# A change to a kernel

A Trainium2 kernel in raw Bass for eight cores. Each change is traced through the code before it is run; then its result is given, and at the end why.

## The inputs

From the reference program:

~~~python
kernel_name = 'mk_seq_preln_d1_jaxref_2048_e87a02'
def setup_inputs(seed: int = 0):
    np.random.seed(seed)
    _w = jnp.asarray
    def _L0_attn_setup():
        import jax, jax.numpy as jnp
        import numpy as np
        H, DH, DR = (16, 128, 64)
        DN = DH - DR
        EPS = 1e-06
        def rmsnorm(x, w):
            return x * jax.lax.rsqrt(jnp.mean(x * x, axis=-1, keepdims=True) + EPS) * w
        def apply_rope(x, f):
            B, S, Hh, dr = x.shape
            xp = x.reshape(B, S, Hh, dr // 2, 2)
            x0, x1 = (xp[..., 0], xp[..., 1])
            cos, sin = (f[..., 0], f[..., 1])
            r0 = x0 * cos - x1 * sin
            r1 = x0 * sin + x1 * cos
            return jnp.stack([r0, r1], axis=-1).reshape(B, S, Hh, dr)
        key = jax.random.key(seed)
        ks = jax.random.split(key, 6)
        B, S, D, DL = (2, 2048, 2048, 512)
        x = jax.random.normal(ks[0], (B, S, D), jnp.float32)
        pos = jnp.arange(S, dtype=jnp.float32)[:, None]
        inv = 1.0 / 10000.0 ** (jnp.arange(0, DR, 2, dtype=jnp.float32) / DR)
        theta = pos * inv
        freqs = jnp.stack([jnp.cos(theta), jnp.sin(theta)], axis=-1)
        sc = lambda k, sh: jax.random.normal(k, sh, jnp.float32) * 0.02
        wq_w = sc(ks[1], (H * DH, D))
        wq_b = jnp.zeros((H * DH,), jnp.float32)
        wkv_a_w = sc(ks[2], (DL, D))
        wkv_b_w = sc(ks[3], (2 * H * DH, DL))
        norm_w = jnp.ones((DL,), jnp.float32)
        out_w = sc(ks[4], (D, H * DH))
        out_b = jnp.zeros((D,), jnp.float32)
        return dict(x=x, freqs=freqs, wq_w=wq_w, wq_b=wq_b, wkv_a_w=wkv_a_w, wkv_b_w=wkv_b_w, norm_w=norm_w, out_w=out_w, out_b=out_b)
    _L0_attn_in = _L0_attn_setup()
    def _L0_ffn_setup():
        import jax, jax.numpy as jnp
        import numpy as np
        B, S, H, I = (1, 64, 2048, 6144)
        def _quantized_matmul(x, w, scale):
            wq = w.astype(jnp.float8_e4m3fn).astype(x.dtype)
            y = jnp.einsum('bsi,io->bso', x, wq)
            return y * scale
        key = jax.random.key(seed)
        ks = jax.random.split(key, 7)
        return {'x': jax.random.normal(ks[0], (B, S, H), dtype=jnp.float32), 'gate_w': jax.random.normal(ks[1], (H, I), dtype=jnp.float32) * 0.02, 'up_w': jax.random.normal(ks[2], (H, I), dtype=jnp.float32) * 0.02, 'down_w': jax.random.normal(ks[3], (I, H), dtype=jnp.float32) * 0.02, 'gate_scale': jax.random.uniform(ks[4], (I,), dtype=jnp.float32, minval=0.5, maxval=1.5), 'up_scale': jax.random.uniform(ks[5], (I,), dtype=jnp.float32, minval=0.5, maxval=1.5), 'down_scale': jax.random.uniform(ks[6], (H,), dtype=jnp.float32, minval=0.5, maxval=1.5)}
    _L0_ffn_in = _L0_ffn_setup()
    _d = {
        "L0_attn_x": _L0_attn_in["x"],
        "L0_attn_freqs": _L0_attn_in["freqs"],
        "L0_attn_wq_w": _L0_attn_in["wq_w"],
        "L0_attn_wq_b": _L0_attn_in["wq_b"],
        "L0_attn_wkv_a_w": _L0_attn_in["wkv_a_w"],
        "L0_attn_wkv_b_w": _L0_attn_in["wkv_b_w"],
        "L0_attn_norm_w": _L0_attn_in["norm_w"],
        "L0_attn_out_w": _L0_attn_in["out_w"],
        "L0_attn_out_b": _L0_attn_in["out_b"],
        "L0_ffn_gate_w": _L0_ffn_in["gate_w"],
        "L0_ffn_up_w": _L0_ffn_in["up_w"],
        "L0_ffn_down_w": _L0_ffn_in["down_w"],
        "L0_ffn_gate_scale": _L0_ffn_in["gate_scale"],
        "L0_ffn_up_scale": _L0_ffn_in["up_scale"],
        "L0_ffn_down_scale": _L0_ffn_in["down_scale"],
    }
    _x0 = _d["L0_attn_x"]
    _d["L0_attn_x"] = jax.random.normal(jax.random.fold_in(jax.random.key(seed), 1), (4, 2048, 2048), dtype=_x0.dtype)
    del _x0
    return _d
~~~

## The kernel

This version passes the check below. Parts that the changes do not touch are left out, as marked.

~~~python
import numpy as np
import ml_dtypes
import contextlib
import concourse.bass as bass
import concourse.mybir as mybir
from concourse.bass_utils import run_bass_kernel_spmd
from concourse.alu_op_type import AluOpType as Op
F32 = mybir.dt.float32
BF16 = mybir.dt.bfloat16
FP8 = mybir.dt.float8e4
I32 = mybir.dt.int32
AFT = mybir.ActivationFunctionType
AX = mybir.AxisListType
bfd = ml_dtypes.bfloat16
SS = 1.0 / float(np.sqrt(128.0))
SQRT_MAGIC = 0x1FBD1DF5
VW = 130
def head_plan(h):
    jobs = []
    if h < 15:
        n = h + 1
        v = [(("V", h // 4 + 1, 4 * (h % 4) + i), 4) for i in range(4)] if h < 12 else []
        jobs = [(("K", n, 0), 4), (("Q", n, 0), 16), (("K", n, 1), 4), (("K", n, 2), 4), (("Q", n, 1), 16),
                (("K", n, 3), 4), (("N", n), 3)]
        jobs += v[0:1] + [(("X", n), 1)] + v[1:2] + [(("Y", n), 1)] + v[2:]
    steps = [[] for _ in range(12)]
    ends = [[] for _ in range(12)]
    total = sum(u for _, u in jobs)
    done = 0
    s = 0
    for job, u in jobs:
        at = 0
        while at < u:
            quota = -(-(s + 1) * total // 12)
            take = min(u - at, quota - done)
            if take <= 0:
                s += 1
                continue
            steps[s].append((job, at, take))
            at += take
            done += take
        ends[s].append(job)
    if h > 0:
        steps[1].insert(0, (("O", h - 1, 1), 0, 4))
        ends[1].insert(0, ("O", h - 1, 1))
    steps[5].insert(0, (("O", h, 0), 0, 4))
    ends[5].insert(0, ("O", h, 0))
    return steps, ends
def first_plan():
    jobs = [("Q", 0, 0), ("Q", 0, 1), ("K", 0, 0), ("K", 0, 1), ("V", 0, 0), ("K", 0, 2), ("K", 0, 3), ("V", 0, 1),
            ("N", 0), ("V", 0, 2), ("V", 0, 3), ("X", 0), ("V", 0, 4), ("V", 0, 5), ("Y", 0)]
    return jobs + [("V", 0, tt) for tt in range(6, 16)]
UNITS = {"Q": 16, "K": 4, "V": 4, "N": 3, "X": 1, "Y": 1, "O": 4}
KIND_COUNT = {
    "T": lambda n, half: 2 * n + half + 1,
    "Q": lambda h, qb: 2 * h + qb + 1,
    "K": lambda h, tb: 4 * h + tb + 1,
    "V": lambda g, tt: 16 * g + tt + 1,
    "N": lambda h: h + 1,
    "X": lambda h: h + 1,
    "Y": lambda h: h + 1,
    "O": lambda h, qb: 2 * h + qb + 1,
}
def count(job):
    return KIND_COUNT[job[0]](*job[1:])
def build_nc():
    nc = bass.Bass("TRN2", target_bir_lowering=False)
    def din(name, shape, dt=F32):
        return nc.dram_tensor(name, shape, dt, kind="ExternalInput")
    xq_d = din("xq", [1024, 2048])
    xo_d = din("xo", [1024, 2048])
    wkva_d = din("wkva", [4, 128, 2048])
# ... lines 73 to 76 left out
    gu_d = din("gu", [48, 128, 4096])
    dn_d = din("dn", [4, 128, 48 * 512])
# ... lines 79 to 84 left out
    out_d = nc.dram_tensor("out", [1024, 2048], F32, kind="ExternalOutput")
    res_d = nc.dram_tensor("res_scr", [1024, 2048], F32, kind="Internal")
    es = contextlib.ExitStack()
    sem = lambda n: es.enter_context(nc.semaphore(n))
    A = bass.AP
    place = [16512]
    def at(name, cols, dt, offset):
        return nc.alloc_sbuf_tensor_at(name, [128, cols], dt, offset=offset)
    def take(nbytes):
        place[0] += nbytes
        return place[0] - nbytes
# ... lines 96 to 114 left out
    XQT = at("XQT", 16384, BF16, o_xqt)
    OT = at("OT", 16384, BF16, o_ot)
    LATT = at("LATT", 8192, BF16, o_latt)
    VB = [at("VBa", 8320, BF16, o_vb0), at("VBb", 8320, BF16, o_vb1)]
    KB = [at("KBa", 2048, BF16, o_kb), at("KBb", 2048, BF16, o_kb + 4096)]
    QB = [at("QBa", 1024, BF16, o_qb), at("QBb", 1024, BF16, o_qb + 2048)]
    WQ = [at(f"WQ{i}", 2048, BF16, o_wq + 4096 * i) for i in range(3)]
    WK = [at(f"WK{i}", 512, BF16, o_wk + 1024 * i) for i in range(2)]
    WV = [at(f"WV{i}", 2048, BF16, o_wv + 4096 * i) for i in range(2)]
    KSQ = at("KSQ", 2048, BF16, o_ksq)
    QSQ = at("QSQ", 1024, BF16, o_qsq)
    ON = [at("ONa", 512, BF16, o_on), at("ONb", 512, BF16, o_on + 1024)]
    P = [at(f"P{i}", 1024, BF16, o_p + 2048 * i) for i in range(4)]
    X = [at(f"X{i}", 2048, F32, o_ot + 8192 * i) for i in range(4)]
    XOT = [at("XOTa", 8192, BF16, o_vb0), at("XOTb", 8192, BF16, o_vb1)]
    WKVA = [at(f"WKVA{i}", 2048, BF16, o_wolo + 4096 * i) for i in range(4)]
    LATU = at("LATU", 2048, F32, o_wolo + 16384)
    LSQ = at("LSQ", 2048, BF16, o_wolo + 24576)
    RS = at("RS", 512, F32, o_wolo + 28672)
    XH = [at(f"XH{i}", 2048, BF16, o_ksq + 4096 * i) for i in range(4)]
    WO = ([at(f"WO{i}", 2048, BF16, o_wolo + 4096 * i) for i in range(8)]
          + [at(f"WO{8 + i}", 2048, BF16, o_vb0 + 4096 * i) for i in range(4)]
          + [at(f"WO{12 + i}", 2048, BF16, o_latt + 4096 * i) for i in range(4)])
    RES = [at("RES0", 2048, F32, o_wq), at("RES1", 2048, F32, o_wq + 8192), at("RES2", 2048, F32, o_kb),
# ... lines 139 to 141 left out
    W8 = [at(f"W8{i}", 4096, FP8, o_vb1 + 4096 * i) for i in range(4)]
    FUSE = at("FUSE", 49152, BF16, o_ot)
    SIL = [at(f"SIL{i}", 512, BF16, o_qb + 1024 * i) for i in range(3)]
    WD = [at("WDa", 24576, FP8, o_kb), at("WDb", 24576, FP8, o_xqt)]
    RB = [at(f"RB{i}", 512, F32, o_ksq + 2048 * i) for i in range(4)]
    OB = [at(f"OB{i}", 512, F32, o_ksq + 8192 + 2048 * i) for i in range(3)]
    OUTB = at("OUTB", 2048, F32, o_bc)
    DSC = at("DSC", 2048, F32, o_bc)
    CF = at("CF", 256, F32, o_cf)
    CB = at("CB", 512, BF16, o_cb)
    IDF, WQB, NORMW, GSC, USC = CF[:, 0:128], CF[:, 128:144], CF[:, 144:148], CF[:, 148:196], CF[:, 196:244]
    IDB, ONES, MASK = CB[:, 0:128], CB[:, 128:256], A(CB, 256, [[512, 128], [128, 2], [1, 128]])
    so = [o_small]
    def small(name, cols, dt=F32):
        so[0] += 32 * (-(-cols * 4 // 32))
        return at(name, cols, dt, so[0] - 32 * (-(-cols * 4 // 32)))
# ... lines 158 to 160 left out
    WROPE = small("WROPE", 16)
    WQBG = small("WQBG", 16)
    EPSC = small("EPSC", 2)
    BNS = [small("BNSa", 24), small("BNSb", 24)]
    MV = [small(f"MV{i}", 2) for i in range(4)]
    SD = [small("SDa", 1), small("SDb", 1)]
    RSTD = small("RSTD", 8)
    NM = small("NM", 2)
    M2 = small("M2", 1)
    DG = small("DG", 2)
    ONEF = small("ONEF", 128)
    NBS = small("NBS", 2)
    XX = small("XX", 1)
    Y0 = small("Y0", 1)
    YR = small("YR", 1)
    YT = small("YT", 1)
    NEGB = small("NEGB", 2)
    RL = small("RL", 4)
    PS = es.enter_context(nc.psum_tensor("PS", [128, 4096], F32))
    def bank(i, lo=0, hi=512):
        return PS[:, i * 512 + lo:i * 512 + hi]
    def bankb(i):
        return PS[:, i * 512:(i + 1) * 512].bitcast(BF16)
# ... lines 184 to 192 left out
    d_wo = [sem(f"d_wo{i}") for i in range(4)]
    d_r = [sem(f"d_r{i}") for i in range(4)]
    d_spill = [sem(f"d_spill{i}") for i in range(4)]
    d_gu = [sem(f"d_gu{i}") for i in range(4)]
    d_dn = [sem(f"d_dn{i}") for i in range(2)]
# ... lines 198 to 202 left out
    v_var = sem("v_var")
    v_xh = sem("v_xh")
    v_latt = sem("v_latt")
    v_q = sem("v_q")
    v_ksq = sem("v_ksq")
    v_qsq = sem("v_qsq")
    v_n = sem("v_n")
    v_x = sem("v_x")
    v_y = sem("v_y")
    v_v = sem("v_v")
# ... lines 213 to 215 left out
    v_add = sem("v_add")
# ... lines 217 to 219 left out
    s_t = sem("s_t")
# ... lines 221 to 223 left out
    s_k = sem("s_k")
    s_o = sem("s_o")
    s_exp = sem("s_exp")
    s_silu = sem("s_silu")
    g_res = sem("g_res")
    t_rope = sem("t_rope")
    t_t = sem("t_t")
    t_lat = sem("t_lat")
    t_ss = sem("t_ss")
    t_q = sem("t_q")
    t_k = sem("t_k")
    t_n = sem("t_n")
    t_x = sem("t_x")
    t_y = sem("t_y")
    t_v = sem("t_v")
    t_o = sem("t_o")
    t_s = sem("t_s")
    t_av = sem("t_av")
    t_p = sem("t_p")
    t_g = sem("t_g")
    t_u = sem("t_u")
    t_d = sem("t_d")
    ENDED = {"T": t_t, "Q": t_q, "K": t_k, "N": t_n, "X": t_x, "Y": t_y, "V": t_v, "O": t_o}
    EVICTED = {"T": s_t, "Q": v_q, "K": s_k, "N": v_n, "X": v_x, "Y": v_y, "V": v_v, "O": s_o}
    PLAN = [head_plan(h) for h in range(16)]
    order = [("T", n, half) for n in range(16) for half in range(2)] + first_plan()
    for h in range(16):
        for st in PLAN[h][0]:
            order += [job for job, lo, _ in st if lo == 0]
    order += [("O", 15, 1)]
    order += [("T", 16 + t, half) for t in range(8) for half in range(2)]
    RING = {job: i for i, job in enumerate(order)}
    def ring(job):
        return 6 + RING[job] % 2
    def ring_prev(job):
        return order[RING[job] - 2] if RING[job] >= 2 else None
    def step(gs):
        h, s = divmod(gs, 12)
        qb, j = (0, s) if s < 4 else (1, s - 4)
        off = max(0, j - 4 * qb) * 128
        return h, s, qb, j, off
    def masked(s):
        return s < 4 or s >= 8
    def mask_count(gs):
        h, s = divmod(gs, 12)
        return 8 * h + (s + 1 if s < 4 else s - 3)
    def p_ap(gs, lo, n):
        return A(P[gs % 4], lo, [[1024, 128], [512, 2], [1, n]])
    def ffn_order():
        return [(2 * g + k, qb) for g in range(24) for qb in range(2) for k in range(2)]
    FFN = ffn_order()
    FIDX = {x: i for i, x in enumerate(FFN)}
    def sync_prog(e):
        e.dma_start(out=CB[:, :], in_=cb_d.ap()[:, :]).then_inc(d_idb, 16)
        for n in range(4):
            e.dma_start(out=X[n][:, :], in_=xq_d.ap()[n * 128:(n + 1) * 128, :]).then_inc(d_x[n], 16)
        e.dma_start(out=CF[:, :], in_=cf_d.ap()[:, :]).then_inc(d_const, 16)
        e.dma_start(out=C2s[0:64, :], in_=c2_d.ap()[:, :]).then_inc(d_const, 16)
        e.dma_start(out=M2s[0:64, :], in_=m2_d.ap()[:, :]).then_inc(d_const, 16)
        for n in range(4, 16):
            src = xq_d if n < 8 else xo_d
            e.wait_ge(v_xh, n - 3)
            e.dma_start(out=X[n % 4][:, :], in_=src.ap()[(n % 8) * 128:(n % 8 + 1) * 128, :]).then_inc(d_x[n % 4], 16)
        e.dma_start(out=OUTB[:, :], in_=A(outb_d, 0, [[0, 128], [1, 2048]])).then_inc(d_outb, 16)
        for t in range(8):
            if t < 2:
                e.wait_ge(t_q, count(("Q", 15, 1)))
                e.wait_ge(t_k, count(("K", 15, 3)))
            elif t < 4:
                e.wait_ge(t_av, 192)
                e.wait_ge(t_o, 32)
            else:
                e.wait_ge(d_spill[t % 4], 16 * (t // 4))
                e.wait_ge(v_xh, 16 + t - 3)
            e.dma_start(out=RES[t % 4][:, :], in_=xq_d.ap()[t * 128:(t + 1) * 128, :]).then_inc(d_r[t % 4], 16)
            if t >= 2:
                e.wait_ge(v_add, 4 * (t - 1))
                e.dma_start(out=res_d.ap()[(t - 2) * 128:(t - 1) * 128, :],
                            in_=RES[(t - 2) % 4][:, :]).then_inc(d_spill[(t - 2) % 4], 16)
        for t in range(6, 8):
            e.wait_ge(v_add, 4 * (t + 1))
            e.dma_start(out=res_d.ap()[t * 128:(t + 1) * 128, :],
                        in_=RES[t % 4][:, :]).then_inc(d_spill[t % 4], 16)
        for i in range(4):
            e.wait_ge(d_spill[i], 32)
        e.wait_ge(v_xh, 24)
        e.dma_start(out=DSC[:, :], in_=A(dsc_d, 0, [[0, 128], [1, 2048]])).then_inc(d_dsc, 16)
        for m in range(32):
# ... lines 312 to 314 left out
            else:
                e.wait_ge(t_t, 48)
            e.dma_start(out=RB[m % 4][:, :],
                        in_=res_d.ap()[t * 128:(t + 1) * 128, db * 512:(db + 1) * 512]).then_inc(d_rb[m % 4], 16)
            if m >= 3:
                q = m - 3
# ... lines 321 to 326 left out
                        in_=OB[q % 3][:, :]).then_inc(d_ob[q % 3], 16)
        for i in range(3):
            e.wait_ge(d_ob[i], 16 * len(range(i, 32, 3)))
    def gpsimd_prog(e):
        for dl in range(4):
            e.dma_start(out=WKVA[dl][:, :], in_=wkva_d.ap()[dl, :, :]).then_inc(d_wkva[dl], 16)
        def load_wo(c0, c1):
            for c in range(c0, c1):
                e.dma_start(out=WO[c][:, :], in_=wo_d.ap()[c * 128:(c + 1) * 128, :]).then_inc(d_wo[c // 4], 16)
        for h in range(16):
            if h >= 3:
                e.wait_ge(t_q, count(("Q", h - 3, 1)))
            e.dma_start(out=WQ[h % 3][:, :], in_=wq_d.ap()[h, :, :]).then_inc(d_wq[h % 3], 16)
            if h >= 2:
                e.wait_ge(t_k, count(("K", h - 2, 3)))
            e.dma_start(out=WK[h % 2][:, :], in_=wk_d.ap()[h, :, :]).then_inc(d_wk[h % 2], 16)
            if h in (0, 1, 3, 7):
                g = (0, 1, 3, 7).index(h)
                if g >= 2:
                    e.wait_ge(t_v, count(("V", g - 2, 15)))
                e.dma_start(out=WV[g % 2][:, :], in_=wv_d.ap()[g, :, :]).then_inc(d_wv[g % 2], 16)
            if 4 <= h < 8:
                load_wo(2 * (h - 4), 2 * (h - 4) + 2)
        e.wait_ge(t_av, 144)
        load_wo(8, 12)
        e.wait_ge(t_k, count(("K", 15, 3)))
        load_wo(12, 16)
        for i in range(4):
            e.wait_ge(t_av, 192)
            e.dma_start(out=W8[i][:, :], in_=gu_d.ap()[i, :, :]).then_inc(d_gu[i], 16)
        e.wait_ge(d_outb, 16)
        for t in range(8):
            e.wait_ge(d_r[t % 4], 16 * (t // 4 + 1))
            e.tensor_tensor(RES[t % 4][:, :], RES[t % 4][:, :], OUTB[:, :], Op.add).then_inc(g_res, 1)
        for io in range(4, 48):
            last = FIDX[(io - 4, 1)]
            e.wait_ge(t_u, last + 1)
            e.dma_start(out=W8[io % 4][:, :], in_=gu_d.ap()[io, :, :]).then_inc(d_gu[io % 4], 16)
            if io == 12:
                for i in range(4):
                    e.wait_ge(d_spill[i], 32)
                e.wait_ge(v_xh, 24)
                e.dma_start(out=WD[0][:, :], in_=dn_d.ap()[0, :, :]).then_inc(d_dn[0], 16)
        e.wait_ge(t_u, 96)
        e.dma_start(out=WD[1][:, :], in_=dn_d.ap()[1, :, :]).then_inc(d_dn[1], 16)
        for db in range(2, 4):
            e.wait_ge(t_d, 8 * (db - 1))
            e.dma_start(out=WD[db % 2][:, :], in_=dn_d.ap()[db, :, :]).then_inc(d_dn[db % 2], 16)
        for i in range(2):
            e.wait_ge(d_dn[i], 32)
    def vector_prog(e):
        nch = [0]
        def chain(ins):
            nch[0] += 1
            ins.then_inc(v_chain, 1)
            e.wait_ge(v_chain, nch[0])
        def stats(n):
            e.wait_ge(d_x[n % 4], 16 * (n // 4 + 1))
            for k in range(4):
                ins = e.bn_stats(BNS[n % 2][:, 6 * k:6 * k + 6], X[n % 4][:, k * 512:(k + 1) * 512])
            chain(ins)
            e.bn_aggr(MV[n % 4][:, 0:2], BNS[n % 2][:, 0:24]).then_inc(v_var, 1)
        def normalise(n):
            e.wait_ge(s_sd, n + 1)
            e.wait_ge(v_var, n + 1)
            chain(e.reciprocal(RSTD[:, n % 8:n % 8 + 1], SD[n % 2][:, 0:1]))
            if n >= 4:
                e.wait_ge(t_t, count(("T", n - 4, 1)))
            e.tensor_scalar(XH[n % 4][:, :], X[n % 4][:, :], MV[n % 4][:, 0:1], RSTD[:, n % 8:n % 8 + 1],
                            Op.subtract, Op.mult).then_inc(v_xh, 1)
        def latent(tb):
            e.wait_ge(s_rs, tb + 1)
            chain(e.reciprocal(RS[:, :], RS[:, :]))
            for dl in range(4):
                e.wait_ge(s_lat, 4 * tb + dl + 1)
                e.tensor_mul(LATT[:, dl * 2048 + tb * 512:dl * 2048 + tb * 512 + 512],
                             LATU[:, dl * 512:(dl + 1) * 512], RS[:, :]).then_inc(v_latt, 1)
        def evict(job):
            kind = job[0]
            b = ring(job)
            if kind == "Q":
                _, h, qb = job
                e.wait_ge(t_q, count(job))
                e.tensor_scalar(QB[h % 2][:, qb * 512:(qb + 1) * 512], bank(b), WROPE[:, h:h + 1],
                                WQBG[:, h:h + 1], Op.mult, Op.add).then_inc(v_q, 1)
                if qb == 1:
                    e.wait_ge(v_q, count(job))
                    e.tensor_mul(QSQ[:, :], QB[h % 2][:, :], QB[h % 2][:, :]).then_inc(v_qsq, 1)
            elif kind == "K":
                _, h, tb = job
                if tb == 3:
                    e.wait_ge(s_k, count(job))
                    e.tensor_mul(KSQ[:, :], KB[h % 2][:, :], KB[h % 2][:, :]).then_inc(v_ksq, 1)
            elif kind == "V":
                _, g, tt = job
                e.wait_ge(t_v, count(job))
                e.tensor_copy(A(VB[g % 2], tt * 4 * VW, [[8320, 128], [VW, 4], [1, 128]]),
                              bank(b)).then_inc(v_v, 1)
            elif kind == "N":
                e.wait_ge(t_n, count(job))
                e.tensor_reduce(NM[:, 0:1], bank(b, 0, 16), AX.X, Op.max)
                e.tensor_reduce(NM[:, 1:2], bank(b, 16, 24), AX.X, Op.max).then_inc(v_n, 1)
            elif kind == "X":
                e.wait_ge(t_x, count(job))
                chain(e.tensor_reduce(M2[0:2, 0:1], PS[0:2, b * 512:b * 512 + 128], AX.X, Op.max))
                e.tensor_scalar(DG[0:2, 0:2], IDF[0:2, 0:2], M2[0:2, 0:1], None, Op.mult).then_inc(v_x, 1)
            elif kind == "Y":
                h = job[1]
                e.wait_ge(t_y, count(job))
                chain(e.tensor_copy(NBS[:, 0:2], bank(b, 0, 2)))
                chain(e.tensor_scalar(XX[:, 0:1], NBS[:, 0:1], NBS[:, 1:2], None, Op.mult))
                chain(e.tensor_scalar(Y0[:, 0:1].bitcast(I32), XX[:, 0:1].bitcast(I32), 1, None,
                                      Op.logical_shift_right))
                chain(e.tensor_scalar(Y0[:, 0:1].bitcast(I32), Y0[:, 0:1].bitcast(I32), float(SQRT_MAGIC), None,
                                      Op.add))
                chain(e.reciprocal(YR[:, 0:1], Y0[:, 0:1]))
                chain(e.scalar_tensor_tensor(YT[:, 0:1], XX[:, 0:1], YR[:, 0:1], Y0[:, 0:1], Op.mult, Op.add))
                if h >= 2:
                    e.wait_ge(s_exp, 12 * (h - 1))
                e.tensor_scalar(NEGB[:, h % 2:h % 2 + 1], YT[:, 0:1], -0.5 * SS, None, Op.mult).then_inc(v_y, 1)
        def mask(gs):
            h, s, qb, j, off = step(gs)
            if masked(s):
                e.wait_ge(s_exp, gs + 1)
                e.tensor_mul(p_ap(gs, off, 128), p_ap(gs, off, 128), MASK).then_inc(v_mask, 1)
        def heads_out(gs):
            h, s, qb, j, off = step(gs)
            if j % 2 == 0 or j < 4 * qb:
                return
            bk = (j // 2) % 2
            b = 4 + bk
            e.wait_ge(t_av, gs + 1)
            chain(e.reciprocal(RL[:, 2 * bk:2 * bk + 2], A(PS, b * 512 + 128, [[4096, 128], [256, 2]])))
            if bk == 0 and h > 0:
                e.wait_ge(t_o, count(("O", h - 1, qb)))
            for k in range(2):
                ins = e.tensor_scalar(ON[qb][:, (2 * bk + k) * 128:(2 * bk + k + 1) * 128],
                                      bank(b, 256 * k, 256 * k + 128), RL[:, 2 * bk + k:2 * bk + k + 1], None, Op.mult)
            ins.then_inc(v_on, 1)
        e.memset(EPSC[:, 0:1], 1.0e-5)
        e.memset(EPSC[:, 1:2], 1.0e-6)
# ... lines 468 to 483 left out
        latent(2)
        e.wait_ge(t_lat, 16)
        for g in range(2):
            e.memset(A(VB[g], 128, [[8320, 128], [VW, 64]]), 1.0).then_inc(v_ones, 1)
        e.wait_ge(v_wqb, 1)
        for job in first_plan():
            evict(job)
            if job == ("Q", 0, 1):
                latent(3)
        mask(0)
        for h in range(16):
            for s in range(12):
                gs = h * 12 + s
                for job in PLAN[h][1][s]:
                    if job[0] != "O":
                        evict(job)
                if gs + 1 < 192:
                    mask(gs + 1)
                heads_out(gs)
        for t in range(8):
            r = RES[t % 4]
            e.wait_ge(g_res, t + 1)
            for d in range(4):
                e.wait_ge(t_p, 4 * t + d + 1)
                e.tensor_add(r[:, d * 512:(d + 1) * 512], bank(d), r[:, d * 512:(d + 1) * 512]).then_inc(v_add, 1)
                e.wait_ge(v_add, 4 * t + d + 1)
                ins = e.bn_stats(BNS[t % 2][:, 6 * d:6 * d + 6], r[:, d * 512:(d + 1) * 512])
            chain(ins)
            e.bn_aggr(MV[t % 4][:, 0:2], BNS[t % 2][:, 0:24]).then_inc(v_var, 1)
            e.wait_ge(v_var, 16 + t + 1)
            e.wait_ge(s_sd, 16 + t + 1)
            chain(e.reciprocal(RSTD[:, t % 8:t % 8 + 1], SD[t % 2][:, 0:1]))
            if t >= 2:
                e.wait_ge(t_t, count(("T", 16 + t - 2, 1)))
            e.tensor_scalar(XH2[t % 2][:, :], r[:, :], MV[t % 4][:, 0:1], RSTD[:, t % 8:t % 8 + 1],
                            Op.subtract, Op.mult).then_inc(v_xh, 1)
        for f, (io, qb) in enumerate(FFN):
            e.wait_ge(t_u, f + 1)
            e.wait_ge(s_silu, f + 1)
            e.scalar_tensor_tensor(FUSE[:, io * 1024 + qb * 512:io * 1024 + qb * 512 + 512], bank(2 * (f % 3) + 1),
                                   USC[:, io:io + 1], SIL[f % 3][:, :], Op.mult, Op.mult).then_inc(v_fuse, 1)
        e.wait_ge(d_dsc, 16)
        for m in range(32):
# ... lines 527 to 533 left out
    def scalar_prog(e):
        def sqrt_var(n):
            e.wait_ge(v_var, n + 1)
            if n >= 2:
                e.wait_ge(v_xh, n - 1)
            e.activation(SD[n % 2][:, 0:1], MV[n % 4][:, 1:2], AFT.Sqrt, bias=EPSC[:, 0:1], scale=1.0).then_inc(s_sd, 1)
        def transposed(n):
            for half in range(2):
                job = ("T", n, half)
                e.wait_ge(t_t, count(job))
                if n < 8:
                    out = A(XQT, half * 8 * 1024 + n * 128, [[16384, 128], [1024, 8], [1, 128]])
                elif n < 16:
                    out = A(XOT[n // 4 - 2], half * 8 * 512 + (n % 4) * 128, [[8192, 128], [512, 8], [1, 128]])
                else:
                    out = A(X2T, half * 8 * 1024 + (n - 16) * 128, [[16384, 128], [1024, 8], [1, 128]])
                e.activation(out, bankb(ring(job)), AFT.Identity).then_inc(s_t, 1)
        def lat_out(tb, dl):
            e.wait_ge(t_lat, 4 * tb + dl + 1)
            if tb > 0:
                e.wait_ge(t_ss, tb)
            e.activation(LSQ[:, dl * 512:(dl + 1) * 512], bank(dl), AFT.Square).then_inc(s_lsq, 1)
            if tb > 0:
                e.wait_ge(v_latt, 4 * tb)
            e.activation(LATU[:, dl * 512:(dl + 1) * 512], bank(dl), AFT.Identity,
                         scale=NORMW[:, dl:dl + 1]).then_inc(s_lat, 1)
        def rms(tb):
            e.wait_ge(t_ss, tb + 1)
            if tb > 0:
                e.wait_ge(v_latt, 4 * tb)
            e.activation(RS[:, :], bank(4), AFT.Sqrt, bias=EPSC[:, 1:2], scale=1.0 / 512).then_inc(s_rs, 1)
        def evict(job):
            if job[0] == "K":
                _, h, tb = job
                e.wait_ge(t_k, count(job))
                e.activation(KB[h % 2][:, tb * 512:(tb + 1) * 512], bank(ring(job)), AFT.Identity).then_inc(s_k, 1)
            elif job[0] == "O":
                _, h, qb = job
                e.wait_ge(t_o, count(job))
                e.activation(OT[:, h * 1024 + qb * 512:h * 1024 + qb * 512 + 512], bankb(ring(job))[:, 0:512],
                             AFT.Identity).then_inc(s_o, 1)
        def exps(gs):
            h, s, qb, j, off = step(gs)
            w = 512 - off
            e.wait_ge(t_s, gs + 1)
            if s == 0:
                e.wait_ge(v_y, h + 1)
            if gs >= 4:
                e.wait_ge(t_av, gs - 3)
            e.activation(p_ap(gs, off, w), A(PS, (gs % 2) * 1024 + off, [[4096, 128], [512, 2], [1, w]]), AFT.Exp,
                         bias=NEGB[:, h % 2:h % 2 + 1], scale=SS).then_inc(s_exp, 1)
        e.wait_ge(d_const, 48)
        sqrt_var(0)
# ... lines 587 to 600 left out
        for job in first_plan():
# ... lines 602 to 614 left out
        for f, (io, qb) in enumerate(FFN):
# ... lines 616 to 619 left out
    def tensor_prog(e):
        def ring_free(job):
            before = ring_prev(job)
            if before is not None:
                e.wait_ge(EVICTED[before[0]], count(before))
        def transposes(n, xh):
            e.wait_ge(v_xh, n + 1)
            for half in range(2):
                job = ("T", n, half)
                ring_free(job)
                for k in range(8):
                    c = half * 8 + k
                    mm = e.matmul(bankb(ring(job))[:, k * 128:(k + 1) * 128], xh[:, c * 128:(c + 1) * 128], IDB,
                                  is_transpose=True, start=(k == 0), stop=(k == 7))
                mm.then_inc(t_t, 1)
        def xh_block(c, tb):
            if tb < 2:
                return XQT[:, c * 1024 + tb * 512:c * 1024 + tb * 512 + 512]
            return XOT[tb - 2][:, c * 512:(c + 1) * 512]
        def lat(tb, dl):
            if tb == 0:
                e.wait_ge(d_wkva[dl], 16)
            else:
                e.wait_ge(s_lat, 4 * (tb - 1) + dl + 1)
            if dl == 0:
                e.wait_ge(s_t, 8 * (tb + 1))
            for c in range(16):
                mm = e.matmul(bank(dl), WKVA[dl][:, c * 128:(c + 1) * 128], xh_block(c, tb),
                              start=(c == 0), stop=(c == 15))
            mm.then_inc(t_lat, 1)
        def sumsq(tb):
            e.wait_ge(s_lsq, 4 * tb + 4)
            if tb > 0:
                e.wait_ge(s_rs, tb)
            for dl in range(4):
                mm = e.matmul(bank(4), ONES, LSQ[:, dl * 512:(dl + 1) * 512], start=(dl == 0), stop=(dl == 3))
            mm.then_inc(t_ss, 1)
        def work(job, lo, n):
            kind = job[0]
            b = ring(job)
            last = lo + n == UNITS[kind]
            if lo == 0:
                ring_free(job)
            if kind == "Q":
                _, h, qb = job
                if lo == 0 and qb == 0:
                    e.wait_ge(d_wq[h % 3], 16 * (h // 3 + 1))
                for c in range(lo, lo + n):
                    mm = e.matmul(bank(b), WQ[h % 3][:, c * 128:(c + 1) * 128], xh_block(c, qb),
                                  start=(c == 0), stop=(c == 15))
            elif kind == "K":
                _, h, tb = job
                if lo == 0 and tb == 0:
                    e.wait_ge(d_wk[h % 2], 16 * (h // 2 + 1))
                if lo == 0 and h == 0:
                    e.wait_ge(v_latt, 4 * (tb + 1))
                for dl in range(lo, lo + n):
                    mm = e.matmul(bank(b), WK[h % 2][:, dl * 128:(dl + 1) * 128],
                                  LATT[:, dl * 2048 + tb * 512:dl * 2048 + tb * 512 + 512],
                                  start=(dl == 0), stop=(dl == 3))
            elif kind == "V":
                _, g, tt = job
                if lo == 0 and tt == 0:
                    e.wait_ge(d_wv[g % 2], 16 * (g // 2 + 1))
                if lo == 0 and g == 0:
                    e.wait_ge(v_latt, 4 * (tt // 4 + 1))
                for dl in range(lo, lo + n):
                    mm = e.matmul(bank(b), LATT[:, dl * 2048 + tt * 128:dl * 2048 + (tt + 1) * 128],
                                  WV[g % 2][:, dl * 512:(dl + 1) * 512], start=(dl == 0), stop=(dl == 3))
            elif kind == "N":
                h = job[1]
                if lo == 0:
                    e.wait_ge(v_ksq, h + 1)
                    e.wait_ge(v_qsq, h + 1)
                for k in range(8 * lo, 8 * (lo + n)):
                    sq = KSQ[:, k * 128:(k + 1) * 128] if k < 16 else QSQ[:, (k - 16) * 128:(k - 15) * 128]
                    mm = e.matmul(bank(b, k, k + 1), sq, ONES[:, 0:1], start=(k == 0), stop=(k == 23))
            elif kind == "X":
                e.wait_ge(v_n, job[1] + 1)
                mm = e.matmul(PS[0:2, b * 512:b * 512 + 128], NM[:, 0:2], IDF, start=True, stop=True)
            elif kind == "Y":
                e.wait_ge(v_x, job[1] + 1)
                mm = e.matmul(bank(b, 0, 2), ONEF[0:2, 0:128], DG[0:2, 0:2], start=True, stop=True)
            else:
                _, h, qb = job
                e.wait_ge(v_on, 4 * h + 2 * qb + 2)
                for i in range(4):
                    mm = e.matmul(bankb(b)[:, i * 128:(i + 1) * 128], ON[qb][:, i * 128:(i + 1) * 128], IDB,
                                  is_transpose=True, start=(i == 0), stop=(i == 3))
            if last:
                mm.then_inc(ENDED[kind], 1)
        def scores(gs):
            h, s, qb, j, off = step(gs)
            if s == 0:
                e.wait_ge(s_k, count(("K", h, 3)))
                e.wait_ge(v_q, count(("Q", h, 1)))
            if gs >= 2:
                e.wait_ge(s_exp, gs - 1)
            for o in range(2):
                mm = e.matmul(PS[:, (gs % 2) * 1024 + o * 512 + off:(gs % 2) * 1024 + o * 512 + 512],
                              KB[h % 2][:, o * 1024 + j * 128:o * 1024 + (j + 1) * 128],
                              QB[h % 2][:, qb * 512 + off:qb * 512 + 512], start=True, stop=True)
            mm.then_inc(t_s, 1)
        def values(gs):
            h, s, qb, j, off = step(gs)
            g = h // 4
            if s == 0 and h % 4 == 0:
                e.wait_ge(v_v, count(("V", g, 15)))
                e.wait_ge(v_ones, 2)
            if masked(s):
                e.wait_ge(v_mask, mask_count(gs))
            else:
                e.wait_ge(s_exp, gs + 1)
            i0 = max(0, j - 4 * qb)
            for i in range(i0, 4):
                bk = i // 2
                if j == 0 and i % 2 == 0 and h * 2 + qb > 0:
                    e.wait_ge(v_on, 4 * h + 2 * qb + bk - 1)
                for o in range(2):
                    mm = e.matmul(bank(4 + bk, 256 * (i % 2), 256 * (i % 2) + 129),
                                  P[gs % 4][:, o * 512 + i * 128:o * 512 + (i + 1) * 128],
                                  A(VB[g % 2], ((o * 8 + j) * 4 + h % 4) * VW, [[8320, 128], [1, 129]]),
                                  start=(j == 0 and o == 0 and i % 2 == 0),
                                  stop=(j == 4 * qb + i and o == 1), skip_group_check=True)
            mm.then_inc(t_av, 1)
        e.wait_ge(d_idb, 16)
        for n in range(4):
            transposes(n, XH[n % 4])
        e.wait_ge(v_c2, 1)
        e.matmul(bank(5, 0, 16), M2s[0:64, :], C2Q[0:64, 0:16], start=True, stop=True).then_inc(t_rope, 1)
        for tb in range(4):
            for dl in range(4):
# ... lines 752 to 757 left out
        for job in first_plan():
            work(job, 0, UNITS[job[0]])
            if job == ("Q", 0, 0):
                sumsq(3)
        scores(0)
        for h in range(16):
            for s in range(12):
                gs = h * 12 + s
                if gs + 1 < 192:
                    scores(gs + 1)
                for job, lo, n in PLAN[h][0][s]:
                    work(job, lo, n)
                values(gs)
        work(("O", 15, 1), 0, 4)
        for t in range(8):
            for d in range(4):
                if t == 0 and d == 0:
                    e.wait_ge(s_o, 32)
                    e.wait_ge(s_exp, 192)
                if t > 0:
                    e.wait_ge(v_add, 4 * (t - 1) + d + 1)
                for c in range(16):
                    if t == 0 and d == 0 and c % 4 == 0:
                        e.wait_ge(d_wo[c // 4], 64)
                    mm = e.matmul(bank(d), OT[:, c * 1024 + t * 128:c * 1024 + (t + 1) * 128],
                                  WO[c][:, d * 512:(d + 1) * 512], start=(c == 0), stop=(c == 15))
                mm.then_inc(t_p, 1)
                if t > 0 and d == 1:
                    transposes(16 + t - 1, XH2[(t - 1) % 2])
        for f, (io, qb) in enumerate(FFN):
            if qb == 0:
                e.wait_ge(d_gu[io % 4], 16 * (io // 4 + 1))
            if f == 0:
                e.wait_ge(v_add, 32)
            if f == 2:
                e.wait_ge(s_t, 48)
            if f < 2:
                e.wait_ge(s_t, 40)
            if f >= 3:
                e.wait_ge(s_silu, f - 2)
            for c in range(16):
                mm = e.matmul(bank(2 * (f % 3)), W8[io % 4][:, c * 128:(c + 1) * 128],
                              X2T[:, c * 1024 + qb * 512:c * 1024 + qb * 512 + 512], start=(c == 0), stop=(c == 15))
            mm.then_inc(t_g, 1)
            if f >= 3:
                e.wait_ge(v_fuse, f - 2)
            for c in range(16):
                mm = e.matmul(bank(2 * (f % 3) + 1), W8[io % 4][:, 2048 + c * 128:2048 + (c + 1) * 128],
                              X2T[:, c * 1024 + qb * 512:c * 1024 + qb * 512 + 512], start=(c == 0), stop=(c == 15))
            mm.then_inc(t_u, 1)
            if f == 0:
                transposes(23, XH2[1])
        e.wait_ge(v_fuse, 96)
        for m in range(32):
            db, t = divmod(m, 8)
            if t == 0:
                e.wait_ge(d_dn[db % 2], 16 * (db // 2 + 1))
            if m >= 2:
                e.wait_ge(v_out, m - 1)
            for c in range(48):
                mm = e.matmul(bank(6 + m % 2), FUSE[:, c * 1024 + t * 128:c * 1024 + (t + 1) * 128],
                              WD[db % 2][:, c * 512:(c + 1) * 512], start=(c == 0), stop=(c == 47))
            mm.then_inc(t_d, 1)
    with nc.Block() as blk:
        blk.sync(sync_prog)
        blk.gpsimd(gpsimd_prog)
# ... lines 824 to 828 left out
_NC = [None]
# ... lines 830 to 837 left out
    def strips(w, n, width):
        k = w.shape[1] // 128
        return con(w.reshape(n, width, k, 128).transpose(0, 3, 2, 1)).reshape(n, 128, k * width)
# ... lines 841 to 874 left out
def _m2_np():
    m2 = np.zeros((64, 128), dtype=np.float32)
    for i in range(32):
        for cc in range(2):
            for d in range(2):
                m2[2 * i + cc, 64 + 2 * i + d] = 1.0
    return m2
def _cb_np(h):
    i = np.arange(128)[:, None]
    j = np.arange(128)[None, :]
    cb = np.ones((128, 512), dtype=np.float32)
    cb[:, 0:128] = np.eye(128)
    cb[:, 256:384] = (i <= j)
    cb[:, 384:512] = float(h)
    return np.ascontiguousarray(cb.astype(bfd))
~~~

## The check

Each version is built for the chip and then run in the instruction-level simulator with its race detector on. The run must end, and the outputs must be finite and agree with the reference within bounds. A version can fail by a data race, a semaphore race, a deadlock, NaN or inf, wrong values, a read of memory that it has not written, or a refusal by the build. The simulator fills memory that was never written with NaN and refuses most reads of bytes that still belong to an earlier tile. The race detector takes semaphore waits and drains, with what follows from them, as order. Queue order serves between TensorE's matmuls and transposes, except in the row-tile case below; on another engine it does not order a compute instruction's write after an earlier compute instruction's read, whatever the distance. It also counts as data races, when nothing orders them, two engines on one PSUM bank and 32-partition quadrant, reads included; two matmuls from different row tiles of one tiling mode into one bank and quadrant; and two Pool instructions in which different Q7 cores both read or both write the same 16 partitions, the cores being counted from each operand's start partition. A wait on an engine's compute instruction covers its earlier compute instructions. Most reads of SBUF or PSUM bytes last written under another tensor's name are refused, padding included.

## Change 1, to the kernel above

~~~diff
--- before.py
+++ after.py
@@ -15,42 +15,49 @@
 SS = 1.0 / float(np.sqrt(128.0))
 SQRT_MAGIC = 0x1FBD1DF5
 VW = 130
+A_SPLIT = [5, 5, 6, 5, 5, 6]
 def head_plan(h):
-    jobs = []
+    steps = [[] for _ in range(12)]
+    ends = [[] for _ in range(12)]
+    def put(s, job, lo=0, n=None):
+        n = UNITS[job[0]] if n is None else n
+        steps[s].append((job, lo, n))
+        if lo + n == UNITS[job[0]]:
+            ends[s].append(job)
     if h < 15:
         n = h + 1
-        v = [(("V", h // 4 + 1, 4 * (h % 4) + i), 4) for i in range(4)] if h < 12 else []
-        jobs = [(("K", n, 0), 4), (("Q", n, 0), 16), (("K", n, 1), 4), (("K", n, 2), 4), (("Q", n, 1), 16),
-                (("K", n, 3), 4), (("N", n), 3)]
-        jobs += v[0:1] + [(("X", n), 1)] + v[1:2] + [(("Y", n), 1)] + v[2:]
-    steps = [[] for _ in range(12)]
-    ends = [[] for _ in range(12)]
-    total = sum(u for _, u in jobs)
-    done = 0
-    s = 0
-    for job, u in jobs:
-        at = 0
-        while at < u:
-            quota = -(-(s + 1) * total // 12)
-            take = min(u - at, quota - done)
-            if take <= 0:
-                s += 1
-                continue
-            steps[s].append((job, at, take))
-            at += take
-            done += take
-        ends[s].append(job)
-    if h > 0:
-        steps[1].insert(0, (("O", h - 1, 1), 0, 4))
-        ends[1].insert(0, ("O", h - 1, 1))
-    steps[5].insert(0, (("O", h, 0), 0, 4))
-    ends[5].insert(0, ("O", h, 0))
+        side = {0: [("K", n, 0)], 1: [("K", n, 1)], 2: [("K", n, 2)], 3: [("K", n, 3)], 8: [("N", n)],
+                9: [("X", n)], 10: [("Y", n)]}
+        if h < 12:
+            for i, st in enumerate((5, 7, 9, 11)):
+                side.setdefault(st, []).append(("V", h // 4 + 1, 4 * (h % 4) + i))
+    else:
+        side = {}
+    for s in range(12):
+        if h > 0 and s == 2:
+            put(s, ("O", h - 1, 1))
+        if s == 6:
+            put(s, ("O", h, 0))
+        if h < 15 and s < 6:
+            at = sum(A_SPLIT[3 * (s // 3):s])
+            first = A_SPLIT[s] // 2
+            put(s, ("Q", n, s // 3), at, first)
+            for job in side.get(s, []):
+                put(s, job)
+            put(s, ("Q", n, s // 3), at + first, A_SPLIT[s] - first)
+        else:
+            for job in side.get(s, []):
+                put(s, job)
+    if h == 15:
+        for k in range(28):
+            s = 7 + k // 6
+            put(s, ("P", 0, k // 16), k % 16, 1)
     return steps, ends
 def first_plan():
     jobs = [("Q", 0, 0), ("Q", 0, 1), ("K", 0, 0), ("K", 0, 1), ("V", 0, 0), ("K", 0, 2), ("K", 0, 3), ("V", 0, 1),
             ("N", 0), ("V", 0, 2), ("V", 0, 3), ("X", 0), ("V", 0, 4), ("V", 0, 5), ("Y", 0)]
     return jobs + [("V", 0, tt) for tt in range(6, 16)]
-UNITS = {"Q": 16, "K": 4, "V": 4, "N": 3, "X": 1, "Y": 1, "O": 4}
+UNITS = {"Q": 16, "K": 4, "V": 4, "N": 3, "X": 1, "Y": 1, "O": 4, "P": 16}
 KIND_COUNT = {
     "T": lambda n, half: 2 * n + half + 1,
     "Q": lambda h, qb: 2 * h + qb + 1,
@@ -60,6 +67,7 @@
     "X": lambda h: h + 1,
     "Y": lambda h: h + 1,
     "O": lambda h, qb: 2 * h + qb + 1,
+    "P": lambda t, d: 4 * t + d + 1,
 }
 def count(job):
     return KIND_COUNT[job[0]](*job[1:])
@@ -243,20 +251,28 @@
     t_g = sem("t_g")
     t_u = sem("t_u")
     t_d = sem("t_d")
-    ENDED = {"T": t_t, "Q": t_q, "K": t_k, "N": t_n, "X": t_x, "Y": t_y, "V": t_v, "O": t_o}
-    EVICTED = {"T": s_t, "Q": v_q, "K": s_k, "N": v_n, "X": v_x, "Y": v_y, "V": v_v, "O": s_o}
+    ENDED = {"T": t_t, "Q": t_q, "K": t_k, "N": t_n, "X": t_x, "Y": t_y, "V": t_v, "O": t_o, "P": t_p}
+    EVICTED = {"T": s_t, "Q": v_q, "K": s_k, "N": v_n, "X": v_x, "Y": v_y, "V": v_v, "O": s_o, "P": v_add}
     PLAN = [head_plan(h) for h in range(16)]
-    order = [("T", n, half) for n in range(16) for half in range(2)] + first_plan()
+    order = [(("T", n, half), 6 + half) for n in range(16) for half in range(2)]
+    order += [(job, 5 + i % 3) for i, job in enumerate(first_plan())]
     for h in range(16):
         for st in PLAN[h][0]:
-            order += [job for job, lo, _ in st if lo == 0]
-    order += [("O", 15, 1)]
-    order += [("T", 16 + t, half) for t in range(8) for half in range(2)]
-    RING = {job: i for i, job in enumerate(order)}
+            order += [(job, 6 + job[2] % 2 if job[0] == "P" else 6 if job[0] == "Q" else 7)
+                      for job, lo, _ in st if lo == 0]
+    order += [(("P", 0, 2), 6), (("P", 0, 3), 7), (("O", 15, 1), 6)]
+    order += [(("T", 16 + t, half), 6 + half) for t in range(8) for half in range(2)]
+    BANK = dict(order)
+    assert len(BANK) == len(order)
+    BEFORE = {}
+    latest = {}
+    for job, b in order:
+        BEFORE[job] = latest.get(b)
+        latest[b] = job
     def ring(job):
-        return 6 + RING[job] % 2
+        return BANK[job]
     def ring_prev(job):
-        return order[RING[job] - 2] if RING[job] >= 2 else None
+        return BEFORE[job]
     def step(gs):
         h, s = divmod(gs, 12)
         qb, j = (0, s) if s < 4 else (1, s - 4)
@@ -269,6 +285,8 @@
         return 8 * h + (s + 1 if s < 4 else s - 3)
     def p_ap(gs, lo, n):
         return A(P[gs % 4], lo, [[1024, 128], [512, 2], [1, n]])
+    def out_bank(t, d):
+        return 6 + d % 2 if t == 0 else d
     def ffn_order():
         return [(2 * g + k, qb) for g in range(24) for qb in range(2) for k in range(2)]
     FFN = ffn_order()
@@ -333,6 +351,9 @@
         def load_wo(c0, c1):
             for c in range(c0, c1):
                 e.dma_start(out=WO[c][:, :], in_=wo_d.ap()[c * 128:(c + 1) * 128, :]).then_inc(d_wo[c // 4], 16)
+        def load_wd(db, k):
+            e.dma_start(out=WD[db % 2][:, k * 4096:(k + 1) * 4096],
+                        in_=dn_d.ap()[db, :, k * 4096:(k + 1) * 4096]).then_inc(d_dn[db % 2], 16)
         for h in range(16):
             if h >= 3:
                 e.wait_ge(t_q, count(("Q", h - 3, 1)))
@@ -362,18 +383,21 @@
             last = FIDX[(io - 4, 1)]
             e.wait_ge(t_u, last + 1)
             e.dma_start(out=W8[io % 4][:, :], in_=gu_d.ap()[io, :, :]).then_inc(d_gu[io % 4], 16)
-            if io == 12:
+            if io == 14:
                 for i in range(4):
                     e.wait_ge(d_spill[i], 32)
                 e.wait_ge(v_xh, 24)
-                e.dma_start(out=WD[0][:, :], in_=dn_d.ap()[0, :, :]).then_inc(d_dn[0], 16)
+            if io in range(14, 38, 4):
+                load_wd(0, (io - 14) // 4)
         e.wait_ge(t_u, 96)
-        e.dma_start(out=WD[1][:, :], in_=dn_d.ap()[1, :, :]).then_inc(d_dn[1], 16)
+        for k in range(6):
+            load_wd(1, k)
         for db in range(2, 4):
             e.wait_ge(t_d, 8 * (db - 1))
-            e.dma_start(out=WD[db % 2][:, :], in_=dn_d.ap()[db, :, :]).then_inc(d_dn[db % 2], 16)
+            for k in range(6):
+                load_wd(db, k)
         for i in range(2):
-            e.wait_ge(d_dn[i], 32)
+            e.wait_ge(d_dn[i], 192)
     def vector_prog(e):
         nch = [0]
         def chain(ins):
@@ -490,26 +514,36 @@
             evict(job)
             if job == ("Q", 0, 1):
                 latent(3)
+        def add(t, d):
+            r = RES[t % 4]
+            if d == 0:
+                e.wait_ge(g_res, t + 1)
+            e.wait_ge(t_p, 4 * t + d + 1)
+            e.tensor_add(r[:, d * 512:(d + 1) * 512], bank(out_bank(t, d)), r[:, d * 512:(d + 1) * 512]).then_inc(v_add, 1)
+            e.wait_ge(v_add, 4 * t + d + 1)
+            ins = e.bn_stats(BNS[t % 2][:, 6 * d:6 * d + 6], r[:, d * 512:(d + 1) * 512])
+            if d == 3:
+                chain(ins)
+                e.bn_aggr(MV[t % 4][:, 0:2], BNS[t % 2][:, 0:24]).then_inc(v_var, 1)
         mask(0)
         for h in range(16):
             for s in range(12):
                 gs = h * 12 + s
                 for job in PLAN[h][1][s]:
-                    if job[0] != "O":
+                    if job[0] == "P":
+                        add(job[1], job[2])
+                    elif job[0] != "O":
                         evict(job)
                 if gs + 1 < 192:
                     mask(gs + 1)
-                heads_out(gs)
+                if gs > 0:
+                    heads_out(gs - 1)
+        heads_out(191)
         for t in range(8):
             r = RES[t % 4]
-            e.wait_ge(g_res, t + 1)
             for d in range(4):
-                e.wait_ge(t_p, 4 * t + d + 1)
-                e.tensor_add(r[:, d * 512:(d + 1) * 512], bank(d), r[:, d * 512:(d + 1) * 512]).then_inc(v_add, 1)
-                e.wait_ge(v_add, 4 * t + d + 1)
-                ins = e.bn_stats(BNS[t % 2][:, 6 * d:6 * d + 6], r[:, d * 512:(d + 1) * 512])
-            chain(ins)
-            e.bn_aggr(MV[t % 4][:, 0:2], BNS[t % 2][:, 0:24]).then_inc(v_var, 1)
+                if (t, d) != (0, 0):
+                    add(t, d)
             e.wait_ge(v_var, 16 + t + 1)
             e.wait_ge(s_sd, 16 + t + 1)
             chain(e.reciprocal(RSTD[:, t % 8:t % 8 + 1], SD[t % 2][:, 0:1]))
@@ -700,6 +734,15 @@
             elif kind == "Y":
                 e.wait_ge(v_x, job[1] + 1)
                 mm = e.matmul(bank(b, 0, 2), ONEF[0:2, 0:128], DG[0:2, 0:2], start=True, stop=True)
+            elif kind == "P":
+                _, t, d = job
+                if lo == 0 and d == 0:
+                    e.wait_ge(s_o, 31)
+                for c in range(lo, lo + n):
+                    if d == 0 and c % 4 == 0:
+                        e.wait_ge(d_wo[c // 4], 64)
+                    mm = e.matmul(bank(b), OT[:, c * 1024 + t * 128:c * 1024 + (t + 1) * 128],
+                                  WO[c][:, d * 512:(d + 1) * 512], start=(c == 0), stop=(c == 15))
             else:
                 _, h, qb = job
                 e.wait_ge(v_on, 4 * h + 2 * qb + 2)
@@ -767,22 +810,26 @@
                     scores(gs + 1)
                 for job, lo, n in PLAN[h][0][s]:
                     work(job, lo, n)
-                values(gs)
+                if gs > 0:
+                    values(gs - 1)
+        values(191)
+        work(("P", 0, 1), 12, 4)
+        work(("P", 0, 2), 0, 16)
+        work(("P", 0, 3), 0, 16)
         work(("O", 15, 1), 0, 4)
-        for t in range(8):
+        for t in range(1, 8):
             for d in range(4):
-                if t == 0 and d == 0:
+                if t == 1:
+                    e.wait_ge(s_exp, 192)
+                else:
+                    e.wait_ge(v_add, 4 * (t - 1) + d + 1)
+                if t == 4 and d == 0:
                     e.wait_ge(s_o, 32)
-                    e.wait_ge(s_exp, 192)
-                if t > 0:
-                    e.wait_ge(v_add, 4 * (t - 1) + d + 1)
                 for c in range(16):
-                    if t == 0 and d == 0 and c % 4 == 0:
-                        e.wait_ge(d_wo[c // 4], 64)
                     mm = e.matmul(bank(d), OT[:, c * 1024 + t * 128:c * 1024 + (t + 1) * 128],
                                   WO[c][:, d * 512:(d + 1) * 512], start=(c == 0), stop=(c == 15))
                 mm.then_inc(t_p, 1)
-                if t > 0 and d == 1:
+                if d == 1:
                     transposes(16 + t - 1, XH2[(t - 1) % 2])
         for f, (io, qb) in enumerate(FFN):
             if qb == 0:
@@ -811,7 +858,7 @@
         for m in range(32):
             db, t = divmod(m, 8)
             if t == 0:
-                e.wait_ge(d_dn[db % 2], 16 * (db // 2 + 1))
+                e.wait_ge(d_dn[db % 2], 96 * (db // 2 + 1))
             if m >= 2:
                 e.wait_ge(v_out, m - 1)
             for c in range(48):
~~~

### Trace

1. The hunks in order.
   - `head_plan`: fixed placement of jobs over the 12 steps. It splits Q into pieces, puts `O` at steps 2 and 6, and adds `P` jobs (output projection, t=0) to head 15.
   - `UNITS`, `KIND_COUNT`, `ENDED`, `EVICTED`: entries for `P` (`t_p`, `v_add`).
   - Ring: explicit banks. Banks 5, 6 and 7 serve `first_plan`, bank 6 serves Q, and bank 7 serves the rest. `BEFORE` holds the previous user per bank.
   - `out_bank`: bank 6 or 7 for t=0, else d.
   - gpsimd: `WD` loads are cut into six pieces, `d_dn` totals 192, and the first piece moves to io=14.
   - vector: `add(t, d)` is factored out, `add(0, 0)` is called inside the head loop, and `heads_out` lags by one step.
   - tensor: `P` work, `values` lagging by one, a tail for the rest of t=0, a projection loop from t=1, and `d_dn` waits of 96.

2. Q split. `at = sum(A_SPLIT[3 * (s // 3):s])` gives s=0: at 0, pieces (0,2) and (2,3). At s=2: at 10, pieces (10,3) and (13,3), ending at 16. At s=3 the sum restarts at 0, and s=5 again ends at 16. Every chunk is issued once, `start` falls at c=0 and `stop` at c=15. K and O run in bank 7 while Q accumulates in bank 6. The PSUM page of the Trainium skill confines a `first_mm` clear to its own bank, so the open Q group is not disturbed.

3. `first_plan` has 25 jobs. Bank 5 takes i=0,3,...,24, the last being `("V", 0, 15)`. Does `values(0)` overwrite it early? `e.wait_ge(v_v, count(("V", g, 15)))` is a wait for 16, which covers that eviction. Bank 4 is last read by `rms(3)`. `latent(3)` waits `s_rs` before the V evictions that follow it on vector, so the same wait covers bank 4.

4. Bank 5 also held the `t_rope` product. `("Q", 0, 0)` has `BEFORE` None, so `ring_free` waits for nothing. The reader of that product is in left-out lines of `vector_prog` or `scalar_prog`. If it is on vector before `latent(1)`, then `lat(3, dl)` waiting `s_lat` orders it through `v_latt` 8. The printed lines do not decide this, and nothing rests on it here.

5. Lag of `values` and `heads_out`. At tensor iteration 12h+1, `values(12h)` needs `v_on` up to 4h, which comes from `heads_out(12h-1)` in vector iteration 12h. Ahead of it there stands `mask(12h+1)`, which needs `scores(12h+1)` from tensor iteration 12h. No cycle arises. For qb=1, `values(12h+4)` at iteration 5 needs `heads_out` of s=3, run in vector iteration 4. `O(h,0)` at step 6 needs `v_on` 4h+2, available by then. `O(h-1,1)` at step 2 needs 4h, from vector iteration 12h. P slots: `exps(gs)` needs `t_av` gs-3, which is `values(gs-4)` at tensor iteration gs-3, still ahead of `scores(gs)` at iteration gs-1. The lag holds.

6. Normalisation chain for the next head. N at step 8 needs K3 (step 3) and Q1 (step 5). X at 9 needs `v_n` from vector iteration 8, and Y at 10 needs `v_x` from iteration 9. The exp of the next head's step 0 needs `v_y`, and `mask(12n)` is in vector iteration 11, after Y. These are in order.

7. Operands of `P` in head 15. `for k in range(28)`, `s = 7 + k // 6`: step 7 has c 0..5 of `P(0,0)`, step 8 has c 6..11, step 9 has c 12..15 of `P(0,0)` then c 0..1 of `P(0,1)`, step 10 has c 2..7, and step 11 has c 8..11. OT columns 0..127 of each head need all qb=0 outputs. `s_o` 31 equals `count(("O", 15, 0))`, issued at step 6. The weights need `d_wo` 64 each. `load_wo(8, 12)` waits `t_av` 144, and `load_wo(12, 16)` waits `K(15,3)`, which head 14 issues at step 3. Both loads can finish before head 15 reaches step 7, so tensor can execute `P(0,0)`.

8. The vector side of `P(0,0)`. The final piece (15,1) is in step 9, so `ends[9]` holds `("P", 0, 0)`. In vector iteration gs = 15·12+9 = 189, `add(job[1], job[2])` runs before `mask(gs + 1)` and `heads_out(gs - 1)`. With d == 0 its first line is `e.wait_ge(g_res, t + 1)`, that is `g_res` >= 1. Who increments `g_res`, and when?

9. The only producer is gpsimd:
   `e.tensor_tensor(RES[t % 4][:, :], ..., Op.add).then_inc(g_res, 1)`.
   Ahead of it in the same program stands the unchanged loop `for i in range(4): e.wait_ge(t_av, 192)` with the `W8` loads. The first `g_res` increment therefore needs `t_av` = 192, meaning `values(191)` complete. The sync side is not the obstacle: `RES[0]` for t=0 waits only for `Q(15,1)` and `K(15,3)`.

10. Can tensor reach `t_av` 192 while vector sits in iteration 189? Vector has issued masks up to `mask(189)`, done in iteration 188. `mask_count(189)` has s=9: 8·15 + 9 - 3 = 126, so `v_mask` stands at 126. `values(189)`, in tensor iteration 190, passes and `t_av` becomes 190. `values(190)`, in iteration 191, has s=10, which is masked, and waits `v_mask` 127. That increment belongs to `mask(190)`, placed in vector iteration 189 after the blocked `add(0, 0)`. Hence `t_av` stays at 190 at most.

11. The cycle: vector waits `g_res` 1; gpsimd waits `t_av` 192; tensor waits `v_mask` 127; vector would produce it only after the add. Each wait is unconditional and in a printed line. Scalar cannot break it, since it increments none of `g_res`, `t_av` and `v_mask`. In the earlier version the wait for `g_res` came after all 192 masks, so the gpsimd order was harmless there.

12. Remaining places, briefly. `WD[0]` pieces: io 14, 18, ..., 34 give k 0..5, six loads and 96 on `d_dn[0]`. With db=2 the total is 192, matching the wait. `WD[1]` gets 96 for db=1 and 96 for db=3. Piece width 4096 × 6 = 24576, the full tile. In the tail, `P(0,2)` in bank 6 waits `v_add` 1 through `ring_free`, `P(0,3)` in bank 7 waits `v_add` 2, and `O(15,1)` in bank 6 waits `v_add` 3. The first of these would hang too if the point were reached. The t=1..3 rows read OT qb=0 only, and `s_o` 32 is awaited at t=4, where qb=1 begins. These counts agree.

13. Weighing. The unseen bank 5 reader is a possible early data race, but the printed lines do not show it. The circular wait of steps 8 to 11 occurs on every schedule, in head 15 at step 9. The forecast is a deadlock: the run stops with vector at `g_res` 1, gpsimd at `t_av` 192 and tensor at `v_mask` 127.

Verdict before the run: it deadlocks (chance of passing: 3 in 100).

### Result

The version deadlocked.

~~~text
DeadlockException: Deadlock detected!
simulate(): machine quiescent with 5 timeline(s) still parked — deadlock:
  Core 0: PE waits for DVE, DVE waits for PL, PL waits for PE.
  Core 0: PE is stuck at I-8680 (EventSemaphore, just before kernel.py:782): v_mask (Sem157) is 126 and must be >= 127. DVE I-2072 (TensorTensor, kernel.py:475) would add 1, but comes 6 instructions after I-2066, where DVE is stuck; 1 more instruction would add to it.
  Core 0: DVE is stuck at I-2066 (EventSemaphore, just before kernel.py:522): g_res (Sem172) is 0 and must be >= 1. PL I-466 (TensorTensor, kernel.py:381) would add 1, but comes 10 instructions after I-456, where PL is stuck; 7 more instructions would add to it.
  Core 0: PL is stuck at I-456 (EventSemaphore, just before kernel.py:377): t_av (Sem185) is 190 and must be >= 192. PE I-8684 (Matmult, kernel.py:782) would add 1, but comes 4 instructions after I-8680, where PE is stuck; 1 more instruction would add to it.
  Core 0: ACT is stuck at I-3731 (EventSemaphore, just before kernel.py:607): t_o (Sem183) is 31 and must be >= 32. PE I-8731 (Matmult, kernel.py:750) would add 1, but comes 51 instructions after I-8680, where PE is stuck.
  Core 0: SP is stuck at I-196 (EventSemaphore, just before kernel.py:316): t_av (Sem185) is 190 and must be >= 192. PE I-8684 (Matmult, kernel.py:782) would add 1, but comes 4 instructions after I-8680, where PE is stuck; 1 more instruction would add to it.
~~~

## Trying a fix

Steps 8 to 11 found this fault: DVE awaits g_res 1 in add(0, 0), PL awaits t_av 192 before its W8 loads, PE awaits v_mask 127. Row 0 of RES needs none of those values, so only its Pool add must precede that wait.

~~~diff
--- before.py
+++ after.py
@@ -373,9 +373,11 @@
         e.wait_ge(t_k, count(("K", 15, 3)))
         load_wo(12, 16)
+        e.wait_ge(d_outb, 16)
+        e.wait_ge(d_r[0], 16)
+        e.tensor_tensor(RES[0][:, :], RES[0][:, :], OUTB[:, :], Op.add).then_inc(g_res, 1)
         for i in range(4):
             e.wait_ge(t_av, 192)
             e.dma_start(out=W8[i][:, :], in_=gu_d.ap()[i, :, :]).then_inc(d_gu[i], 16)
-        e.wait_ge(d_outb, 16)
-        for t in range(8):
+        for t in range(1, 8):
             e.wait_ge(d_r[t % 4], 16 * (t // 4 + 1))
             e.tensor_tensor(RES[t % 4][:, :], RES[t % 4][:, :], OUTB[:, :], Op.add).then_inc(g_res, 1)
~~~

The load of RES[0] waits only for Q and K of head 15, so g_res can reach 1 before the W8 loads and add(0, 0) can pass. The total of g_res stays 8. In the tail, P(0,2), P(0,3) and O(15,1) wait for v_add 1, 2 and 3, all reachable. The remaining risk is a race hidden by the deadlock, after the points where the engines are stuck; the printed counts otherwise agree. Chance of passing: 84 in 100.

The patched version passed the check.

The run confirms that the circular wait is gone and shows no second fault or race; it was not run on a chip. The patch cures the fault and keeps the whole change. It gives up a little freedom: the first `W8` loads now also queue behind `d_outb` and `d_r[0]`. The other seven adds stay behind `t_av` 192. The forecast's bank 5 risk rested on left-out lines, and the run reported nothing there.

## Why change 1 failed

The rule comes from the code: each wait precedes, on its own engine, the increment that the next engine needs. Before the change, vector's wait for `g_res` came after every mask, so gpsimd's order did no harm. The Trainium skill's page on debugging hangs names an unsatisfiable set of semaphore waits as a cause of hangs, so a chip would hang too (not run).

The trace in hindsight. The forecast was right. Step 8 asked who raises `g_res`, and steps 9 to 11 closed the cycle.

Step 12 is false in "The first of these would hang too if the point were reached". `work(("P", 0, 2), 0, 16)` comes after `values(191)`, so reaching it means that `t_av` comes to 192. Gpsimd then goes on to raise `g_res`, `add(0, 0)` runs, and the `v_add` 1 wait is met. That is no second fault.

Step 1 is false in "bank 7 serves the rest". In `order`, `P(0,0)`, `P(0,2)` and `O(15,1)` have bank 6, and the `T` jobs have bank 6 + half. Step 12 places the `P` and `O` jobs rightly, and the deadlock does not turn on this.

Step 11 is false in its number "all 192 masks". `mask` is called 192 times, but `masked(s)` holds for 8 of the 12 steps, so there are 8·16 = 128 mask instructions. Its point, that the earlier `g_res` wait came after all of them, stands.

Step 4 left the earlier bank 5 reader open because its lines are left out. The patched version keeps that bank assignment and drew no race report.

To carry over. When a consumer's wait is moved earlier into a pipelined loop, follow its semaphore to the producer and list every wait ahead of that increment on the producer's engine. Check that none of them needs work which the consumer's engine issues only after the moved wait.
